# A change to a kernel

A Trainium2 kernel in raw Bass. Each change is traced through the code before it is run; then its result is given, and at the end why.

## The inputs

From the reference program:

~~~python
kernel_name = 'mk_flamingo_gated_d2_seqx_r4_91c05a'
~~~

The reference program's inputs, by name, type and shape:

~~~text
x: float32 [16, 256, 256]
ctx_1024: float32 [16, 256, 256]
g_xattn: float32 [2]
g_ffn: float32 [2]
L0_xattn_W_q: float32 [256, 1024]
L0_xattn_W_k: float32 [256, 64]
L0_xattn_W_v: float32 [256, 64]
L0_xattn_W_o: float32 [1024, 256]
L0_ffn_U1: float32 [256, 64]
L0_ffn_V1: float32 [64, 1024]
L0_ffn_b1: float32 [1024]
L0_ffn_U2: float32 [1024, 64]
L0_ffn_V2: float32 [64, 256]
L0_ffn_b2: float32 [256]
L1_xattn_Wq: float32 [256, 256]
L1_xattn_bq: float32 [256]
L1_xattn_Wk: float32 [256, 256]
L1_xattn_bk: float32 [256]
L1_xattn_Wv: float32 [256, 256]
L1_xattn_bv: float32 [256]
L1_ffn_w_gate: float32 [1024, 256]
L1_ffn_w_up: float32 [1024, 256]
L1_ffn_w_down: float32 [256, 1024]
~~~

## The kernel

This version passes the check below. Parts that the changes do not touch are left out, as marked.

~~~python
from contextlib import ExitStack
import concourse.bass as bass
from concourse import mybir
F32 = mybir.dt.float32
F32R = mybir.dt.float32r
BF16 = mybir.dt.bfloat16
ALU = mybir.AluOpType
ACT = mybir.ActivationFunctionType
AXX = mybir.AxisListType.X
P = 128
LN_EPS = 1e-5
CLIP = 1e-5
# ... lines 13 to 15 left out
def nth(n):
    return n + CREDIT
def flamingo(nc, x, ctx, g_xattn, g_ffn, Wq0, Wk0, Wv0, Wo0, U1, V1, b1, U2, V2, b2,
             Wq1, bq1, Wk1, bk1, Wv1, bv1, Wg, Wu, Wd, out):
    NB, SEQ, D = x.shape
    DK = Wk0.shape[1]
    PAIRS = Wq0.shape[1] // (2 * DK)
    FF = V1.shape[1]
    TB = SEQ // P
    KD = D // P
    KF = FF // P
    NT = NB * TB
    assert (SEQ, D, DK, PAIRS) == (256, 256, 64, 8) and NB % 2 == 0
    with ExitStack() as whole:
        def sb(name, shape, dt=F32, scope=whole):
            return scope.enter_context(nc.sbuf_tensor(name, shape, dt))
        def sem(name):
            return whole.enter_context(nc.semaphore(name))
        bank = [whole.enter_context(nc.psum_tensor(f"bank{i}", [P, 512], F32)) for i in range(8)]
        x_all = sb("x_all", [P, NT, D])
        ident = sb("ident", [P, P])
# ... lines 37 to 40 left out
        pool_goes, dve_goes, sp_goes = sem("pool_goes"), sem("dve_goes"), sem("sp_goes")
        def counted(name):
            s = sem(name)
            credits.append(s)
            return s
        const_done, const_mask = sem("const_done"), sem("const_mask")
        gates_in, gates_done = sem("gates_in"), sem("gates_done")
        w_in = [sem(f"w_in{i}") for i in range(4)]
        w_high, w_low = sem("w_high"), sem("w_low")
        def split_weights(block, parts, high_sem, low_sem, high0, low0, extra_sync=None, extra_act=None):
            @block.sync
            def _(sp):
                for loads, raw, high, low, landed in parts:
                    for dst, src in loads:
                        sp.dma_start(dst, src).then_inc(landed, 16)
                if extra_sync:
                    extra_sync(sp)
            @block.scalar
            def _(act):
                if extra_act:
                    extra_act(act)
                for loads, raw, high, low, landed in parts:
                    act.wait_ge(landed, 16 * len(loads))
                    act.activation(high, raw, ACT.Copy).then_inc(high_sem, 1)
            @block.vector
            def _(dve):
                for i, (loads, raw, high, low, landed) in enumerate(parts):
                    dve.wait_ge(high_sem, high0 + i + 1)
                    dve.tensor_tensor(low, raw, high.bitcast(F32), ALU.subtract).then_inc(low_sem, 1)
# ... lines 70 to 103 stand in the diff
                act.wait_ge(gates_in, 32)
                act.activation(gates[:, :], gates[:, :], ACT.Tanh).then_inc(gates_done, 1)
            @block.gpsimd
            def _(pool):
                pool.memset(ident[:, :], 0.0).then_inc(const_done, 1)
                pool.memset(mask[:, :], 0.0).then_inc(const_done, 1)
                pool.memset(half[:, :], -0.5).then_inc(const_done, 1)
                pool.wait_ge(const_done, 3)
                pool.affine_select(out=ident[:, :], in_=ident[:, :], compare_op=ALU.not_equal, fill=1.0,
                                   base=0, pattern=[[-1, P]], channel_multiplier=1).then_inc(const_done, 1)
                pool.affine_select(out=mask[:, P:2 * P], in_=mask[:, P:2 * P], compare_op=ALU.is_ge, fill=MASKED,
                                   base=0, pattern=[[-1, P]], channel_multiplier=1).then_inc(const_done, 1)
                pool.wait_ge(const_done, 5)
                pool.tensor_copy(ident16[:, :], ident[:, :]).then_inc(const_mask, 1)
# ... lines 118 to 128 stand in the diff
        stats6 = sb("stats6", [P, TB, 6], F32, p1)
        meanvar = sb("meanvar", [P, TB, 2], F32, p1)
        vare = sb("vare", [P, TB], F32, p1)
        rstd = sb("rstd", [P, TB], F32, p1)
# ... lines 133 to 138 stand in the diff
        rowsum = sb("rowsum", [P, 8, TB], F32, p1)
        rowinv = sb("rowinv", [P, 8, TB], F32, p1)
        BLK = 3 * P
        probs = sb("probs", [P, 8, BLK], F32, p1)
        probsT = sb("probsT", [P, 2, 2, BLK], F32, p1)
        oH, oL = (sb(n, [P, 2, SEQ], F32R, p1) for n in ("oH", "oL"))
        q_bank, s_bank, pT_bank, o_bank, wo_bank, prep_bank = (
            bank[0], bank[1:3], bank[3:5], bank[5], bank[6], bank[7])
        NPAIR = NB * PAIRS
        def there(b0, p):
            return not isinstance(b0, int) or 0 <= b0 * PAIRS + p < NPAIR
        def loop(eng, step):
            for r in range(-5, 1):
                step(0, r)
            with eng.Fori(0, NB // 2 - 1) as it:
                for r in range(1, 2 * PAIRS + 1):
                    step(it * 2, r)
            for r in range(1, 2 * PAIRS + 1):
# ... lines 157 to 166 stand in the diff
                def load(b, par):
                    if not isinstance(b, int) or b >= 2:
                        sp.wait_ge(stats_done, nth(b - 1))
                        sp.wait_ge(cT_mm, nth(b - 1))
                    sp.dma_start(x_all[:, bass.ds(b * TB, TB), :],
                                 x[bass.ds(b, 1), :, :].rearrange("a (t p) d -> p (a t) d", p=P)).then_inc(x_in[par], 16)
                    sp.dma_start(ctx_sb[:, par, :, :],
                                 ctx[bass.ds(b, 1), :, :].rearrange("a (t p) d -> p (a t) d", p=P)).then_inc(ctx_in[par], 16)
                load(0, 0)
                load(1, 1)
                with sp.Fori(1, NB // 2) as it:
# ... lines 178 to 180 left out
            def _(pool):
                def root(b):
                    pool.wait_ge(stats_done, nth(b + 1))
                    pool.sem_inc(pool_goes, 1)
                    pool.tensor_scalar(vare[:, :], meanvar[:, :, 1], LN_EPS, 1.0, ALU.add, ALU.mult).then_inc(var_eps, 1)
                    pool.wait_ge(var_eps, nth(b + 1))
                    pool.tensor_tensor(rstd[:, :], vare[:, :], half[:, 0:TB], ALU.pow).then_inc(rstd_done, 1)
                def normalise(b0, p, h):
                    r = (2 * p + h) % 8
                    pool.wait_ge(inv_done, nth(b0 * PAIRS + p + 1))
                    pool.sem_inc(pool_goes, 1)
                    pool.tensor_scalar(probs[:, r, 0:P], probs[:, r, 0:P], rowinv[:, r, 0:1], 1.0, ALU.mult, ALU.mult)
# ... lines 193 to 203 stand in the diff
            @block.scalar
            def _(act):
                def xT(b, par):
                    act.wait_ge(xT_mm, nth(b + 1))
                    act.activation(xTH[:, par, :, :], prep_bank[:, :].rearrange("p (k n) -> p k n", k=KD), ACT.Copy).then_inc(xT_high, 1)
                def cT(b):
                    act.wait_ge(cT_mm, nth(b + 1))
# ... lines 211 to 218 stand in the diff
                        rows = slice(h * DK, h * DK + DK)
                        act.activation(q_st[rows, p % 2, h, :], q_bank[rows, 0:SEQ], ACT.Copy,
                                       scale=DK ** -0.5).then_inc(q_high, 1)
                def exp(b0, p, h):
                    g = (b0 * PAIRS + p) * 2 + h
                    r = (2 * p + h) % 8
                    act.wait_ge(max_done, nth(g + 1))
                    act.activation(probs[:, r, 0:P], probs[:, r, 0:P], ACT.Exp, bias=negmax[:, r, 0:1], scale=-1.0,
                                   accum_out=rowsum[:, r, 0:1])
                    act.activation(probs[:, r, P:BLK], probs[:, r, P:BLK], ACT.Exp, bias=negmax[:, r, 1:2], scale=-1.0,
                                   accum_out=rowsum[:, r, 1:2]).then_inc(exp_done, 1)
                def pT(b0, p):
                    act.wait_ge(pT_mm, nth((b0 * PAIRS + p) * 2 + 2))
                    act.activation(probsT[:, p % 2, 1, :], pT_bank[1][:, 0:BLK], ACT.Copy).then_inc(pT_odd, 1)
                def o(b0, p):
# ... lines 234 to 242 stand in the diff
                    if there(b0, r + 5):
# ... lines 244 to 258 stand in the diff
                def stats(b, par):
                    dve.wait_ge(x_in[par], 16 * (b // 2 + 1) if isinstance(b, int) else (b - par) * 8 + 16)
                    dve.wait_ge(xn_done, nth(b))
                    for t in range(TB):
                        dve.bn_stats(stats6[:, t, :], x_all[:, b * TB + t, :])
                    dve.drain()
                    for t in range(TB):
                        i = dve.bn_aggr(meanvar[:, t, :], stats6[:, t, :])
                    i.then_inc(stats_done, 1)
                def layernorm(b):
                    dve.wait_ge(rstd_done, nth(b + 1))
                    dve.wait_ge(xT_mm, nth(b))
                    for t in range(TB):
                        i = dve.tensor_scalar(xn[:, t, :], x_all[:, b * TB + t, :], meanvar[:, t, 0:1], rstd[:, t:t + 1],
                                              ALU.subtract, ALU.mult)
                    i.then_inc(xn_done, 1)
                def low(sem_high, n, dst, src, high, sem_low):
                    dve.wait_ge(sem_high, nth(n))
                    dve.tensor_tensor(dst, src, high.bitcast(F32), ALU.subtract).then_inc(sem_low, 1)
                def xT(b, par):
                    low(xT_high, b + 1, xTL[:, par, :, :], prep_bank[:, :].rearrange("p (k n) -> p k n", k=KD),
                        xTH[:, par, :, :], xT_low)
                def cT(b):
# ... lines 282 to 288 stand in the diff
                        dve.wait_ge(q_high, nth((b0 * PAIRS + p) * 2 + h + 1))
                        dve.scalar_tensor_tensor(out=q_st[other, p % 2, h, :], in0=q_bank[rows, 0:SEQ], scalar=DK ** -0.5,
                                                 in1=q_st[rows, p % 2, h, :].bitcast(F32), op0=ALU.mult,
                                                 op1=ALU.subtract).then_inc(q_low, 1)
                def rowmax(b0, p, h):
                    r = (2 * p + h) % 8
                    u = b0 * PAIRS + p
                    dve.wait_ge(s_mm, nth(u * 2 + h + 1))
                    dve.wait_ge(pT_mm, nth((u - 4) * 2 + h + 1))
# ... lines 298 to 300 left out
                    dve.tensor_tensor_reduce(probs[:, r, P:BLK], s_bank[h][:, SEQ:2 * SEQ], mask[:, :], -1.0, -MASKED * 10,
# ... lines 302 to 306 left out
                def pT(b0, p):
                    dve.wait_ge(pT_mm, nth((b0 * PAIRS + p) * 2 + 1))
                    dve.tensor_copy(probsT[:, p % 2, 0, :], pT_bank[0][:, 0:BLK]).then_inc(pT_even, 1)
                def o(b0, p):
                    low(o_high, b0 * PAIRS + p + 1, oL[:, p % 2, :], o_bank[:, 0:SEQ], oH[:, p % 2, :], o_low)
                def residual(b):
                    dve.wait_ge(wo_mm, nth((b + 1) * PAIRS))
                    dve.scalar_tensor_tensor(out=x_all[:, bass.ds(b * TB, TB), :].rearrange("p t d -> p (t d)"),
                                             in0=wo_bank[:, :], scalar=gates[:, 0:1],
# ... lines 316 to 325 stand in the diff
                    if r % PAIRS == 0 and (not isinstance(b, int) or b >= 1):
# ... lines 327 to 350 stand in the diff
            def _(pe):
                def turn(src, k):
                    for t in range(TB):
                        i = pe.transpose(prep_bank[:, k * SEQ + t * P:k * SEQ + (t + 1) * P], src[:, t, k * P:(k + 1) * P], ident[:, :])
# ... lines 355 to 386 stand in the diff
                    if j == 0:
                        pe.wait_ge(xT_low, nth(b + 1))
                    pe.wait_ge(q_low, nth(2 * u))
                    cols = slice(j * P, (j + 1) * P)
                    n = 0
                    for k in range(KD):
                        for w, c in ((WqH, xTH), (WqL, xTH), (WqH, xTL)):
                            i = pe.matmul(q_bank[:, 0:SEQ], w[:, k, cols], c[:, par, k, :], start=(n == 0), stop=(n == 3 * KD - 1))
                            n += 1
                    i.then_inc(q_mm, 1)
                def scores(b0, p, h):
                    u = b0 * PAIRS + p
                    b, par, j = batch_of(b0, p)
                    if j == 0 and h == 0:
                        pe.wait_ge(kv_low, nth(b + 1))
                    pe.wait_ge(q_low, nth(2 * u + h + 1))
                    pe.wait_ge(max_done, nth(2 * u + h - 1))
                    for t in range(TB):
                        ps = s_bank[h][:, t * SEQ:(t + 1) * SEQ]
                        qt = q_st[:, p % 2, h, t * P:(t + 1) * P]
                        pe.matmul(ps, qt, kH[:, par, :], start=True, stop=False)
                        i = pe.matmul(ps, qt, kL[:, par, :], start=False, stop=True)
                    i.then_inc(s_mm, 1)
                def pT(b0, p, h):
                    u = b0 * PAIRS + p
                    pe.wait_ge(norm_done, nth(2 * u + h + 1))
                    pe.wait_ge((pT_even, pT_odd)[h], nth(u))
                    r = (2 * p + h) % 8
                    for n, c in enumerate((0, P, 2 * P)):
                        i = pe.transpose(pT_bank[h][:, n * P:(n + 1) * P], probs[:, r, c:c + P], ident[:, :])
                    i.then_inc(pT_mm, 1)
                def values(b0, p):
                    u = b0 * PAIRS + p
                    b, par, j = batch_of(b0, p)
# ... lines 421 to 426 stand in the diff
                                          probsT[:, p % 2, h, t * SEQ:t * SEQ + SEQ - t * P], start=(t == 0), stop=(t == 1))
                    i.then_inc(pv_mm, 1)
                def project(b0, p):
                    u = b0 * PAIRS + p
                    b, par, j = batch_of(b0, p)
                    pe.wait_ge(o_low, nth(u + 1))
                    if j == 0:
                        pe.wait_ge(x_done, nth(b))
                    n = 0
                    for t in range(TB):
                        for o, w in ((oH, WoH), (oH, WoL), (oL, WoH)):
                            i = pe.matmul(wo_bank[:, t * D:(t + 1) * D], o[:, p % 2, t * P:(t + 1) * P], w[:, j, :],
                                          start=(j == 0 and n == 0), stop=(j == PAIRS - 1), skip_group_check=True)
# ... lines 440 to 446 stand in the diff
                        scores(b0, r + 4, 0)
                    if there(b0, r + 2):
                        pT(b0, r + 2, 0)
                    if there(b0, r + 4):
                        scores(b0, r + 4, 1)
                    if there(b0, r + 2):
                        pT(b0, r + 2, 1)
                    if there(b0, r + 1):
# ... lines 455 to 469 stand in the diff
        CH = 512
        CT = CH // P
        NC = NT // CT
        p2 = ExitStack()
        U1H, U1L = (sb(n, [P, KD, 2 * R], F32R, p2) for n in ("U1H", "U1L"))
        V1H, V1L = (sb(n, [P, FF], F32R, p2) for n in ("V1H", "V1L"))
        V2H, V2L = (sb(n, [P, D], F32R, p2) for n in ("V2H", "V2L"))
        U2s = sb("U2s", [P, KF, R], F32, p2)
        b1T = sb("b1T", [P, KF], F32, p2)
        gb2 = sb("gb2", [P, D], F32, p2)
        raw = ExitStack()
        U1R = sb("U1R", [P, KD, 2 * R], F32, raw)
        V1R = sb("V1R", [P, FF], F32, raw)
        V2R = sb("V2R", [P, D], F32, raw)
        credits.clear()
        n_stats, n_eps, n_rstd, n_xn, n_bias = (counted(n) for n in ("n_stats", "n_eps", "n_rstd", "n_xn", "n_bias"))
        f_xT, f_xTH, f_xTL = counted("f_xT"), counted("f_xTH"), counted("f_xTL")
        f_p, f_pH, f_pL = counted("f_p"), counted("f_pH"), counted("f_pL")
        f_h, f_gelu, f_q, f_qH, f_qL = (counted(n) for n in ("f_h", "f_gelu", "f_q", "f_qH", "f_qL"))
        f_v, f_res = counted("f_v"), counted("f_res")
        second_credits = list(credits)
        w2_in = [sem(f"w2_in{i}") for i in range(4)]
        b2_scaled = sem("b2_scaled")
        with nc.Block() as block:
            def more_loads(sp):
                sp.dma_start(U2s[:, :, :], U2.rearrange("(j p) r -> p j r", p=P)).then_inc(w2_in[3], 16)
                sp.dma_start(b1T[:, :], b1.rearrange("(j p) -> p j", p=P), allow_slow_non_contiguous=True).then_inc(w2_in[3], 16)
                sp.dma_start(gb2[:, :], b2.partition_broadcast(P)).then_inc(w2_in[3], 16)
            @block.gpsimd
            def _(pool):
# ... lines 500 to 503 left out
            split_weights(block, [
                ([(U1R[:, :, 0:R], wq_view(U1)), (U1R[:, :, R:2 * R], wq_view(U1))],
# ... lines 506 to 508 left out
            ], w_high, w_low, 3, 3, more_loads)
        raw.close()
# ... lines 511 to 530 left out
        def inside(c0, k, n):
            return not isinstance(c0, int) or 0 <= c0 + k < n
        with nc.Block() as block:
            @block.gpsimd
            def _(pool):
# ... lines 536 to 550 left out
            def _(dve):
                def stats(c):
                    dve.wait_ge(n_xn, nth(c))
                    for t in range(CT):
                        dve.bn_stats(fst6[:, t, :], x_all[:, c * CT + t, :])
                    dve.drain()
                    for t in range(CT):
                        i = dve.bn_aggr(fmv[:, t, :], fst6[:, t, :])
                    i.then_inc(n_stats, 1)
                def layernorm(c):
                    dve.wait_ge(n_rstd, nth(c + 1))
                    dve.wait_ge(f_xT, nth(c))
                    for t in range(CT):
                        i = dve.tensor_scalar(fxn[:, t, :], x_all[:, c * CT + t, :], fmv[:, t, 0:1], frs[:, t:t + 1],
                                              ALU.subtract, ALU.mult)
                    i.then_inc(n_xn, 1)
                def step(c0, k):
                    if inside(c0, k - 1, NC):
                        c = c0 + k - 1
                        dve.wait_ge(f_qH, nth(c + 1))
                        dve.tensor_tensor(fqL[:, :], qq_bank[:, :], fqH[:, :].bitcast(F32), ALU.subtract).then_inc(f_qL, 1)
                    if inside(c0, k + 1, NC):
                        layernorm(c0 + k + 1)
# ... lines 574 to 581 left out
                    if inside(c0, k + 2, NC):
                        stats(c0 + k + 2)
                    if inside(c0, k + 1, NC):
                        c = c0 + k + 1
                        for j in range(KD):
                            dve.wait_ge(f_xTH, nth(KD * c + j + 1))
                            dve.tensor_tensor(fxL[:, j, :], x_bank[j][:, :], fxH[:, j, :].bitcast(F32), ALU.subtract).then_inc(f_xTL, 1)
                        dve.wait_ge(f_pH, nth(c + 1))
                        dve.tensor_tensor(fps[R:2 * R, (k + 1) % 2, :], p_bank[R:2 * R, :], fps[R:2 * R, (k + 1) % 2, :].bitcast(F32),
                                          ALU.subtract).then_inc(f_pL, 1)
                loop2(dve, step)
            @block.scalar
            def _(act):
# ... lines 595 to 597 left out
                def step(c0, k):
                    if inside(c0, k - 1, NC):
                        act.wait_ge(f_q, nth(c0 + k))
                        act.activation(fqH[:, :], qq_bank[:, :], ACT.Copy).then_inc(f_qH, 1)
                    for f in range(KF):
                        if inside(c0, k, NC):
                            gelu(c0 + k, f)
                        if f == 5 and inside(c0, k + 1, NC):
                            for j in range(KD):
                                act.wait_ge(f_xT, nth(c0 + k + 2))
                                act.activation(fxH[:, j, :], x_bank[j][:, :], ACT.Copy).then_inc(f_xTH, 1)
                    if inside(c0, k + 1, NC):
                        act.wait_ge(f_p, nth(c0 + k + 2))
                        act.activation(fps[:, (k + 1) % 2, :], p_bank[:, :], ACT.Copy).then_inc(f_pH, 1)
                loop2(act, step)
            @block.tensor
            def _(pe):
                def turn(c):
                    pe.wait_ge(n_xn, nth(c + 1))
                    pe.wait_ge(f_xTL, nth(KD * c))
                    for j in range(KD):
                        for t in range(CT):
                            i = pe.transpose(x_bank[j][:, t * P:(t + 1) * P], fxn[:, t, j * P:(j + 1) * P], ident[:, :])
# ... lines 621 to 630 left out
                def up1(c, par, f):
# ... lines 632 to 634 left out
                    cols = slice(f * P, (f + 1) * P)
                    pe.matmul(h_bank[f % 2][:, :], V1H[:, cols], fps[:, par, :], start=True, stop=False)
                    pe.matmul(h_bank[f % 2][:, :], V1L[:, cols], fps[:, par, :], start=False, stop=True).then_inc(f_h, 1)
                def down2(c, f):
# ... lines 639 to 641 left out
                    for g in (f, f + 1):
                        rows = slice((g % 2) * R, (g % 2) * R + R)
                        i = pe.matmul(qq_bank[rows, :], U2s[:, g, :], fh[:, g % 4, :], start=(g < 2), stop=(g >= KF - 2))
                    if f == KF - 2:
                        i.then_inc(f_q, 1)
                def up2(c):
                    pe.wait_ge(f_qL, nth(c + 1))
                    for j in range(2):
                        pe.wait_ge(f_res, nth(2 * (c - 1) + j + 1))
                        for t in range(2):
                            cols = slice((2 * j + t) * P, (2 * j + t + 1) * P)
# ... lines 653 to 677 left out
        raw = ExitStack()
        w3R = [sb(n, [P, KD, D], F32, raw) for n in ("wq3R", "wk3R", "wv3R")]
        credits.clear()
        m_stats, m_eps, m_rstd, m_xn = (counted(n) for n in ("m_stats", "m_eps", "m_rstd", "m_xn"))
        a_xT, a_xTH, a_xTL, a_cT, a_cTH, a_cTL = (counted(n) for n in ("a_xT", "a_xTH", "a_xTL", "a_cT", "a_cTH", "a_cTL"))
        a_k, a_kH, a_kL, a_q, a_qH, a_qL, a_v, a_vb = (counted(n) for n in ("a_k", "a_kH", "a_kL", "a_q", "a_qH", "a_qL", "a_v", "a_vb"))
        a_s, a_max, a_bias, a_exp, a_inv, a_pT, a_pTs, a_o, a_res = (counted(n) for n in (
            "a_s", "a_max", "a_bias", "a_exp", "a_inv", "a_pT", "a_pTs", "a_o", "a_res"))
        third_credits = list(credits)
        w3_in = [sem(f"w3_in{i}") for i in range(4)]
        c_in = [sem("c_in0"), sem("c_in1")]
        with nc.Block() as block:
            def more_loads(sp):
                sp.dma_start(bqT[:, :], bq1.rearrange("(j p) -> p j", p=P), allow_slow_non_contiguous=True).then_inc(w3_in[3], 16)
                sp.dma_start(bkT[:, :], bk1.rearrange("(j p) -> p j", p=P), allow_slow_non_contiguous=True).then_inc(w3_in[3], 16)
                sp.dma_start(bvB[:, :], bv1.partition_broadcast(P)).then_inc(w3_in[3], 16)
                sp.wait_ge(w3_in[3], 48)
            @block.gpsimd
            def _(pool):
                for s in third_credits:
                    pool.sem_inc(s, CREDIT)
            split_weights(block, [
                ([(w3R[i][:, :, :], wq_view(w))], w3R[i][:, :, :], w3[i][0][:, :, :], w3[i][1][:, :, :], w3_in[i])
                for i, w in enumerate((Wq1, Wk1, Wv1))], w_high, w_low, 6, 6, more_loads)
        raw.close()
# ... lines 703 to 709 left out
        axH, axL, acH, acL = (sb(n, [P, 2, KD, SEQ], F32R, p3) for n in ("axH", "axL", "acH", "acL"))
        akH, akL, aqH, aqL = (sb(n, [P, KD, SEQ], F32R, p3) for n in ("akH", "akL", "aqH", "aqL"))
# ... lines 712 to 716 left out
        ap_ = sb("ap", [P, TB, SEQ], F32, p3)
        apT = sb("apT", [P, TB, SEQ], F32, p3)
        xT_b, cT_b, k_b, q_b, v_b, s_b, pT_b, o_b = bank
        def loop3(eng, step):
            for k in range(-3, 0):
                step(0, k)
            with eng.Fori(0, (NB - 4) // 2) as it:
                for k in range(2):
                    step(it * 2, k)
            for k in range(4):
                step(NB - 4, k)
        def halves(t):
            return t[:, :].rearrange("p (k n) -> p k n", k=2)
        with nc.Block() as block:
            @block.sync
            def _(sp):
                def load(b, par):
                    sp.wait_ge(a_cT, nth(b - 1))
                    sp.dma_start(ctx3[:, par, :, :],
                                 ctx[bass.ds(b, 1), :, :].rearrange("a (t p) d -> p (a t) d", p=P)).then_inc(c_in[par], 16)
                with sp.Fori(0, NB // 2) as it:
# ... lines 738 to 740 left out
            def _(pool):
                def step(b0, k):
                    if inside(b0, k + 3, NB):
# ... lines 744 to 751 left out
            def _(act):
                def step(b0, k):
                    b, par = b0 + k, k % 2
                    if inside(b0, k + 2, NB):
                        act.wait_ge(a_xT, nth(b + 3))
                        act.activation(axH[:, par, :, :], halves(xT_b), ACT.Copy).then_inc(a_xTH, 1)
                        act.wait_ge(a_cT, nth(b + 3))
                        act.activation(acH[:, par, :, :], halves(cT_b), ACT.Copy).then_inc(a_cTH, 1)
                    if inside(b0, k + 1, NB):
                        act.wait_ge(a_k, nth(b + 2))
                        for m in range(KD):
                            act.activation(akH[:, m, :], k_b[:, m * SEQ:(m + 1) * SEQ], ACT.Identity, bias=bkT[:, m:m + 1]).then_inc(a_kH, 1)
                    if inside(b0, k, NB):
                        act.wait_ge(a_pT, nth(b + 1))
                        act.activation(apT[:, :, :], halves(pT_b), ACT.Copy).then_inc(a_pTs, 1)
                    if inside(b0, k + 1, NB):
                        act.wait_ge(a_q, nth(b + 2))
                        for m in range(KD):
                            act.activation(aqH[:, m, :], q_b[:, m * SEQ:(m + 1) * SEQ], ACT.Identity, bias=bqT[:, m:m + 1]).then_inc(a_qH, 1)
                        act.wait_ge(a_bias, nth(b + 2))
                        for t in range(TB):
                            act.activation(ap_[:, t, :], s_b[:, t * SEQ:(t + 1) * SEQ], ACT.Exp, bias=abias[:, t:t + 1],
# ... lines 774 to 776 left out
            def _(dve):
                def low(dst, src, high, done):
                    dve.tensor_tensor(dst, src, high.bitcast(F32), ALU.subtract).then_inc(done, 1)
                def low_biased(n, sem_high, dst, src, bias, high, done):
                    for m in range(KD):
                        dve.wait_ge(sem_high, nth(n + KD))
                        dve.scalar_tensor_tensor(out=dst[:, m, :], in0=src[:, m * SEQ:(m + 1) * SEQ], scalar=bias[:, m:m + 1],
                                                 in1=high[:, m, :].bitcast(F32), op0=ALU.add, op1=ALU.subtract).then_inc(done, 1)
                def step(b0, k):
                    b, par = b0 + k, k % 2
                    if inside(b0, k + 3, NB):
# ... lines 788 to 794 left out
                    if inside(b0, k + 2, NB):
                        dve.wait_ge(a_xTH, nth(b + 3))
                        low(axL[:, par, :, :], halves(xT_b), axH[:, par, :, :], a_xTL)
                        dve.wait_ge(a_cTH, nth(b + 3))
                        low(acL[:, par, :, :], halves(cT_b), acH[:, par, :, :], a_cTL)
                    if inside(b0, k + 1, NB):
                        low_biased(KD * (b + 1), a_kH, akL, k_b, bkT, akH, a_kL)
                        low_biased(KD * (b + 1), a_qH, aqL, q_b, bqT, aqH, a_qL)
                    if inside(b0, k, NB):
# ... lines 804 to 809 left out
                    if inside(b0, k + 1, NB):
                        dve.wait_ge(a_v, nth(b + 2))
                        dve.tensor_tensor(av[:, :, :], halves(v_b), bvB[:, :].unsqueeze(1).to_broadcast([P, TB, D]), ALU.add).then_inc(a_vb, 1)
                    if inside(b0, k + 3, NB):
                        dve.wait_ge(m_rstd, nth(b + 4))
                        dve.wait_ge(a_xT, nth(b + 3))
                        for t in range(TB):
                            i = dve.tensor_scalar(mxn[:, t, :], x_all[:, (b + 3) * TB + t, :], mmv[:, t, 0:1], mrs[:, t:t + 1],
                                                  ALU.subtract, ALU.mult)
                        i.then_inc(m_xn, 1)
                    if inside(b0, k + 1, NB):
# ... lines 821 to 832 left out
            def _(pe):
                def turn(dst, src):
                    for j in range(KD):
                        for t in range(TB):
                            i = pe.transpose(dst[:, j * SEQ + t * P:j * SEQ + (t + 1) * P], src[:, t, j * P:(j + 1) * P], ident[:, :])
                    return i
                def rows(dst, w, aH, aL, done):
                    for m in range(KD):
                        n = 0
                        for j in range(KD):
                            for wp, a in ((w[0], aH), (w[1], aH), (w[0], aL)):
                                i = pe.matmul(dst[:, m * SEQ:(m + 1) * SEQ], wp[:, j, m * P:(m + 1) * P], a[:, j, :],
# ... lines 845 to 847 left out
                def by_token(dst, aH, aL, wH, wL, done):
                    for t in range(TB):
                        n = 0
                        for j in range(KD):
                            for a, w in ((aH, wH), (aH, wL), (aL, wH)):
                                i = pe.matmul(dst[:, t * SEQ:(t + 1) * SEQ], a[:, j, t * P:(t + 1) * P], w[:, j, :],
# ... lines 854 to 856 left out
                def step(b0, k):
                    b, par = b0 + k, k % 2
                    nxt = 1 - par
                    if inside(b0, k + 2, NB):
# ... lines 861 to 863 left out
                        pe.wait_ge(c_in[par], 16 * ((b + 2) // 2 + 1) if isinstance(b, int) else (b0 + 2 + k - par) * 8 + 16)
                        pe.wait_ge(a_cTL, nth(b + 2))
                        turn(cT_b, ctx3[:, par, :, :]).then_inc(a_cT, 1)
                    if inside(b0, k + 1, NB):
                        pe.wait_ge(a_cTL, nth(b + 2))
                        pe.wait_ge(a_kL, nth(KD * (b + 1)))
                        rows(k_b, w3[1], acH[:, nxt, :, :], acL[:, nxt, :, :], a_k)
                    if inside(b0, k, NB):
                        pe.wait_ge(a_exp, nth(TB * (b + 1)))
                        pe.wait_ge(a_pTs, nth(b))
                        for j in range(TB):
                            for t in range(TB):
                                i = pe.transpose(pT_b[:, j * SEQ + t * P:j * SEQ + (t + 1) * P], ap_[:, t, j * P:(j + 1) * P], ident[:, :])
                        i.then_inc(a_pT, 1)
                    if inside(b0, k + 1, NB):
                        pe.wait_ge(a_xTL, nth(b + 2))
                        pe.wait_ge(a_qL, nth(KD * (b + 1)))
                        rows(q_b, w3[0], axH[:, nxt, :, :], axL[:, nxt, :, :], a_q)
                    if inside(b0, k, NB):
# ... lines 883 to 890 left out
                    if inside(b0, k + 1, NB):
# ... lines 892 to 905 left out
        raw = ExitStack()
        w4R = [sb(n, [P, 2048], F32, raw) for n in ("wgR", "wuR", "wdR")]
        w4T = [sb(n, [P, 2048], BF16, raw) for n in ("wgQ", "wuQ", "wdQ")]
        part = sb("part", [P, 3], F32, raw)
        wscale = sb("wscale", [P, 3], F32, raw)
        ones = sb("ones", [P, P], F32, raw)
        w4_in = [sem(f"w4_in{i}") for i in range(3)]
        t_part, t_tot, t_mean, t_quant, t_turn, t_ones = (sem(n) for n in ("t_part", "t_tot", "t_mean", "t_quant", "t_turn", "t_ones"))
        credits.clear()
        z_stats, z_eps, z_rstd, z_xn, z_max, z_dq, z_qa, z_qb = (counted(n) for n in (
            "z_stats", "z_eps", "z_rstd", "z_xn", "z_max", "z_dq", "z_qa", "z_qb"))
        z_dq0, z_h2, z_nm, z_rd = (counted(n) for n in ("z_dq0", "z_h2", "z_nm", "z_rd"))
        z_xT, z_xTs, z_g, z_u, z_silu, z_h, z_hmax, z_hdq = (counted(n) for n in (
            "z_xT", "z_xTs", "z_g", "z_u", "z_silu", "z_h", "z_hmax", "z_hdq"))
        z_ha, z_hb, z_hT, z_hTs, z_d, z_res = (counted(n) for n in ("z_ha", "z_hb", "z_hT", "z_hTs", "z_d", "z_res"))
        fourth_credits = list(credits)
        with nc.Block() as block:
            @block.sync
            def _(sp):
                for i, w in enumerate((Wg, Wu, Wd)):
                    sp.dma_start(w4R[i][:, :].rearrange("p (j n) -> p j n", n=w.shape[1]),
                                 w.rearrange("(j p) n -> p j n", p=P)).then_inc(w4_in[i], 16)
            @block.gpsimd
            def _(pool):
# ... lines 930 to 934 left out
            def _(dve):
# ... lines 936 to 951 left out
            def _(pe):
# ... lines 953 to 964 left out
            def _(act):
                for i, dst in enumerate((WgT, WuT, WdT)):
                    act.wait_ge(t_turn, i + 1)
                    flat = dst[:, :, :].rearrange("p a b -> p (a b)")
                    for n in range(2):
                        act.activation(flat[:, n * 1024:(n + 1) * 1024], bank[2 * i + n][:, :].bitcast(BF16), ACT.Copy)
        raw.close()
# ... lines 972 to 985 left out
        stored = [sem("stored0"), sem("stored1")]
# ... lines 987 to 995 left out
        with nc.Block() as block:
            @block.gpsimd
            def _(pool):
# ... lines 999 to 1023 left out
            def _(act):
                def step(i0, k):
# ... lines 1026 to 1040 left out
                    if inside(i0, k - 1, NT):
                        act.wait_ge(z_hT, nth(i))
                        act.wait_ge(z_d, nth(i - 1))
                        act.activation(zhT[:, :, :], hT_bank[:, :].bitcast(BF16).rearrange("p (k n) -> p k n", k=KF), ACT.Copy).then_inc(z_hTs, 1)
                loop4(act, step)
            @block.vector
            def _(dve):
# ... lines 1048 to 1102 left out
            def _(pe):
# ... lines 1104 to 1136 left out
            def _(sp):
                out_v = out.rearrange("b (t p) d -> p (b t) d", p=P)
                def store(b, half_, before):
                    sp.wait_ge(z_res, nth(TB * (b + 1)))
                    sp.sem_inc(sp_goes, 1)
                    if before is not None:
                        sp.wait_ge(stored[half_], before)
                    sp.dma_start(out_v[:, bass.ds(b * TB, TB), :], x_all[:, bass.ds(b * TB, TB), :]).then_inc(stored[half_], 16)
                store(0, 0, None)
                store(1, 1, None)
                with sp.Fori(1, NB // 2) as it:
                    store(it * 2, 0, it * 16)
                    store(it * 2 + 1, 1, it * 16)
                sp.wait_ge(stored[0], 16 * (NB // 2))
                sp.wait_ge(stored[1], 16 * (NB // 2))
# ... lines 1152 to 1171 left out
~~~

## The check

Each version is built for the chip and then run in the instruction-level simulator with its race detector on. The run must end, and the outputs must be finite and agree with the reference within bounds. A version can fail by a data race, a semaphore race, a deadlock, NaN or inf, wrong values, a read of memory that it has not written, or a refusal by the build. The simulator fills memory that was never written with NaN and refuses most reads of bytes that still belong to an earlier tile.

## Change 1, to the kernel above

~~~diff
--- before.py
+++ after.py
@@ -70,34 +70,29 @@
         p1 = ExitStack()
         WqH, WqL = (sb(n, [P, KD, 2 * DK * PAIRS], F32R, p1) for n in ("WqH", "WqL"))
         WoH, WoL = (sb(n, [P, PAIRS, D], F32R, p1) for n in ("WoH", "WoL"))
-        WkH, WkL = (sb(n, [P, KD, 2 * DK], F32R, p1) for n in ("WkH", "WkL"))
-        Wv = sb("Wv", [P, KD, DK], F32, p1)
+        WkvH, WkvL = (sb(n, [P, KD, 2 * DK], F32R, p1) for n in ("WkvH", "WkvL"))
         mask = sb("mask", [P, 2 * P], F32, p1)
         raw = ExitStack()
         WqR = sb("WqR", [P, KD, 2 * DK * PAIRS], F32, raw)
         WoR = sb("WoR", [P, PAIRS, D], F32, raw)
-        WkR = sb("WkR", [P, KD, 2 * DK], F32, raw)
+        WkvR = sb("WkvR", [P, KD, 2 * DK], F32, raw)
         x_in = [sem("x_in0"), sem("x_in1")]
         ctx_in = [sem("ctx_in0"), sem("ctx_in1")]
         stats_done, var_eps, rstd_done, xn_done = (counted(n) for n in (
             "stats_done", "var_eps", "rstd_done", "xn_done"))
         xT_mm, xT_high, xT_low = counted("xT_mm"), counted("xT_high"), counted("xT_low")
         cT_mm, cT_high, cT_low = counted("cT_mm"), counted("cT_high"), counted("cT_low")
-        kv_mm, kv_high, kv_low = counted("kv_mm"), counted("kv_high"), counted("kv_low")
+        kv_mm, kv_high, kv_low, v_mm, v_done = (counted(n) for n in ("kv_mm", "kv_high", "kv_low", "v_mm", "v_done"))
         q_mm, q_high, q_low = counted("q_mm"), counted("q_high"), counted("q_low")
         s_mm, max_done, exp_done, inv_done, norm_done = (counted(n) for n in (
             "s_mm", "max_done", "exp_done", "inv_done", "norm_done"))
         pT_mm, pT_even, pT_odd = counted("pT_mm"), counted("pT_even"), counted("pT_odd")
         pv_mm, o_high, o_low = counted("pv_mm"), counted("o_high"), counted("o_low")
         wo_mm, x_done = counted("wo_mm"), counted("x_done")
-        wv_in = sem("wv_in")
         first_credits = list(credits)
         def wq_view(w):
             return w.rearrange("(k p) n -> p k n", p=P)
         with nc.Block() as block:
-            def more_loads(sp):
-                sp.dma_start(Wv[:, :, :], wq_view(Wv0)).then_inc(wv_in, 16)
-                sp.wait_ge(wv_in, 16)
             def tanh_gates(act):
                 act.dma_start(gates[:, 0:2], g_xattn.partition_broadcast(P)).then_inc(gates_in, 16)
                 act.dma_start(gates[:, 2:4], g_ffn.partition_broadcast(P)).then_inc(gates_in, 16)
@@ -118,11 +113,11 @@
                 for s in first_credits:
                     pool.sem_inc(s, CREDIT)
             split_weights(block, [
-                ([(WkR[:, :, 0:DK], wq_view(Wk0)), (WkR[:, :, DK:2 * DK], wq_view(Wk0))],
-                 WkR[:, :, :], WkH[:, :, :], WkL[:, :, :], w_in[0]),
+                ([(WkvR[:, :, 0:DK], wq_view(Wk0)), (WkvR[:, :, DK:2 * DK], wq_view(Wv0))],
+                 WkvR[:, :, :], WkvH[:, :, :], WkvL[:, :, :], w_in[0]),
                 ([(WqR[:, :, :], wq_view(Wq0))], WqR[:, :, :], WqH[:, :, :], WqL[:, :, :], w_in[1]),
                 ([(WoR[:, :, :], wq_view(Wo0))], WoR[:, :, :], WoH[:, :, :], WoL[:, :, :], w_in[2]),
-            ], w_high, w_low, 0, 0, more_loads, tanh_gates)
+            ], w_high, w_low, 0, 0, None, tanh_gates)
         raw.close()
         ctx_sb = sb("ctx_sb", [P, 2, TB, D], F32, p1)
         xn = sb("xn", [P, TB, D], F32, p1)
@@ -133,6 +128,7 @@
         xTH, xTL = (sb(n, [P, 2, KD, SEQ], F32R, p1) for n in ("xTH", "xTL"))
         cTH, cTL = (sb(n, [P, KD, SEQ], F32R, p1) for n in ("cTH", "cTL"))
         kH, kL = (sb(n, [P, 2, SEQ], F32R, p1) for n in ("kH", "kL"))
+        vT_sb = sb("vT_sb", [P, SEQ], F32, p1)
         v_sb = sb("v_sb", [P, 2, TB * DK], F32, p1)
         q_st = sb("q_st", [P, 2, 2, SEQ], F32R, p1)
         negmax = sb("negmax", [P, 8, TB], F32, p1)
@@ -157,10 +153,9 @@
                 step(NB - 2, r)
         def batch_of(b0, p):
             return b0 + p // PAIRS, (p // PAIRS) % 2, p % PAIRS
-        def next_batch(b0, p):
-            b, par, j = batch_of(b0, p)
-            ok = not isinstance(b, int) or b + 1 < NB
-            return b + 1, 1 - par, ok and there(b0, p)
+        def ahead(b0, r, n):
+            b, par, _ = batch_of(b0, r)
+            return b + n, (par + n) % 2, not isinstance(b, int) or 0 < b + n < NB
         with nc.Block() as block:
             @block.sync
             def _(sp):
@@ -193,11 +188,11 @@
                     pool.tensor_scalar(probs[:, r, P:BLK], probs[:, r, P:BLK], rowinv[:, r, 1:2], 1.0,
                                        ALU.mult, ALU.mult).then_inc(norm_done, 1)
                 def step(b0, r):
-                    nb, _, ok = next_batch(b0, r)
                     if there(b0, r + 3):
                         normalise(b0, r + 3, 0)
                         normalise(b0, r + 3, 1)
-                    if r % PAIRS == 0 and ok:
+                    nb, _, ok = ahead(b0, r, 2)
+                    if r % PAIRS == 4 and ok:
                         root(nb)
                 root(0)
                 loop(pool, step)
@@ -211,8 +206,13 @@
                     act.activation(cTH[:, :, :], prep_bank[:, :].rearrange("p (k n) -> p k n", k=KD), ACT.Copy).then_inc(cT_high, 1)
                 def kv(b, par):
                     act.wait_ge(kv_mm, nth(b + 1))
-                    act.activation(kH[:, par, :], prep_bank[:, 0:SEQ], ACT.Copy)
-                    act.activation(v_sb[:, par, :], prep_bank[:, SEQ:SEQ + TB * DK], ACT.Copy).then_inc(kv_high, 1)
+                    for h in range(2):
+                        act.activation(kH[h * DK:(h + 1) * DK, par, :], prep_bank[0:DK, 0:SEQ], ACT.Copy)
+                    act.wait_ge(v_mm, nth(b))
+                    act.activation(vT_sb[DK:P, :], prep_bank[DK:P, 0:SEQ], ACT.Copy).then_inc(kv_high, 1)
+                def v(b, par):
+                    act.wait_ge(v_mm, nth(b + 1))
+                    act.activation(v_sb[:, par, :], prep_bank[:, SEQ:SEQ + TB * DK], ACT.Copy).then_inc(v_done, 1)
                 def q(b0, p):
                     act.wait_ge(q_mm, nth(b0 * PAIRS + p + 1))
                     for h in range(2):
@@ -234,9 +234,17 @@
                     act.wait_ge(pv_mm, nth(b0 * PAIRS + p + 1))
                     act.activation(oH[:, p % 2, :], o_bank[:, 0:SEQ], ACT.Copy).then_inc(o_high, 1)
                 def step(b0, r):
-                    nb, npar, ok = next_batch(b0, r)
+                    nb, npar, ok = ahead(b0, r, 1)
                     if there(b0, r):
                         o(b0, r)
+                    if ok and r % PAIRS == 1:
+                        cT(nb)
+                    if ok and r % PAIRS == 2:
+                        xT(nb, npar)
+                    if ok and r % PAIRS == 3:
+                        kv(nb, npar)
+                    if ok and r % PAIRS == 4:
+                        v(nb, npar)
                     if there(b0, r + 3):
                         exp(b0, r + 3, 0)
                         exp(b0, r + 3, 1)
@@ -244,15 +252,10 @@
                         q(b0, r + 5)
                     if there(b0, r + 2):
                         pT(b0, r + 2)
-                    if ok and r % PAIRS == 1:
-                        xT(nb, npar)
-                    if ok and r % PAIRS == 2:
-                        cT(nb)
-                    if ok and r % PAIRS == 3:
-                        kv(nb, npar)
+                cT(0)
                 xT(0, 0)
-                cT(0)
                 kv(0, 0)
+                v(0, 0)
                 loop(act, step)
             @block.vector
             def _(dve):
@@ -282,7 +285,11 @@
                     low(cT_high, b + 1, cTL[:, :, :], prep_bank[:, :].rearrange("p (k n) -> p k n", k=KD),
                         cTH[:, :, :], cT_low)
                 def kv(b, par):
-                    low(kv_high, b + 1, kL[:, par, :], prep_bank[:, 0:SEQ], kH[:, par, :], kv_low)
+                    dve.wait_ge(kv_high, nth(b + 1))
+                    for h in range(2):
+                        rows = slice(h * DK, h * DK + DK)
+                        i = dve.tensor_tensor(kL[rows, par, :], prep_bank[0:DK, 0:SEQ], kH[0:DK, par, :].bitcast(F32), ALU.subtract)
+                    i.then_inc(kv_low, 1)
                 def q(b0, p):
                     for h in range(2):
                         rows, other = slice(h * DK, h * DK + DK), slice((1 - h) * DK, (1 - h) * DK + DK)
@@ -316,10 +323,17 @@
                                              in1=x_all[:, bass.ds(b * TB, TB), :].rearrange("p t d -> p (t d)"),
                                              op0=ALU.mult, op1=ALU.add).then_inc(x_done, 1)
                 def step(b0, r):
-                    nb, npar, ok = next_batch(b0, r)
+                    nb, npar, ok = ahead(b0, r, 1)
+                    second, spar, some = ahead(b0, r, 2)
                     b = b0 + r // PAIRS
                     if there(b0, r):
                         o(b0, r)
+                    if ok and r % PAIRS == 1:
+                        cT(nb)
+                    if ok and r % PAIRS == 2:
+                        xT(nb, npar)
+                    if ok and r % PAIRS == 3:
+                        kv(nb, npar)
                     if there(b0, r + 4):
                         rowmax(b0, r + 4, 0)
                         rowmax(b0, r + 4, 1)
@@ -327,24 +341,18 @@
                         residual(b - 1)
                     if there(b0, r + 3):
                         inverse(b0, r + 3)
-                    if ok and r % PAIRS == 1:
-                        layernorm(nb)
+                    if some and r % PAIRS == 6:
+                        layernorm(second)
                     if there(b0, r + 5):
                         q(b0, r + 5)
                     if there(b0, r + 2):
                         pT(b0, r + 2)
-                    if ok and r % PAIRS == 0:
-                        stats(nb, npar)
-                    if ok and r % PAIRS == 1:
-                        xT(nb, npar)
-                    if ok and r % PAIRS == 2:
-                        cT(nb)
-                    if ok and r % PAIRS == 3:
-                        kv(nb, npar)
+                    if some and r % PAIRS == 4:
+                        stats(second, spar)
                 stats(0, 0)
                 layernorm(0)
+                cT(0)
                 xT(0, 0)
-                cT(0)
                 kv(0, 0)
                 loop(dve, step)
             @block.tensor
@@ -355,32 +363,31 @@
                     return i
                 def xT(b):
                     pe.wait_ge(xn_done, nth(b + 1))
-                    pe.wait_ge(kv_low, nth(b))
+                    pe.wait_ge(cT_low, nth(b + 1))
                     for k in range(KD):
                         i = turn(xn, k)
                     i.then_inc(xT_mm, 1)
                 def cT(b, par):
                     pe.wait_ge(ctx_in[par], 16 * (b // 2 + 1) if isinstance(b, int) else (b - par) * 8 + 16)
-                    pe.wait_ge(xT_low, nth(b + 1))
+                    pe.wait_ge(v_done, nth(b))
                     for k in range(KD):
                         i = turn(ctx_sb[:, par, :, :], k)
                     i.then_inc(cT_mm, 1)
                 def kv(b):
                     pe.wait_ge(cT_low, nth(b + 1))
+                    pe.wait_ge(xT_low, nth(b + 1))
                     n = 0
                     for k in range(KD):
-                        for w, c in ((WkH, cTH), (WkL, cTH), (WkH, cTL)):
-                            pe.matmul(prep_bank[:, 0:SEQ], w[:, k, :], c[:, k, :], start=(n == 0), stop=(n == 3 * KD - 1))
+                        for w, c in ((WkvH, cTH), (WkvL, cTH), (WkvH, cTL)):
+                            i = pe.matmul(prep_bank[:, 0:SEQ], w[:, k, :], c[:, k, :], start=(n == 0), stop=(n == 3 * KD - 1))
                             n += 1
+                    i.then_inc(kv_mm, 1)
+                def v(b):
+                    pe.wait_ge(kv_high, nth(b + 1))
                     for t in range(TB):
-                        n = 0
-                        for k in range(KD):
-                            for c in (cTH, cTL):
-                                i = pe.matmul(prep_bank[:, SEQ + t * DK:SEQ + (t + 1) * DK],
-                                              c[:, k, t * P:(t + 1) * P].bitcast(F32), Wv[:, k, :],
-                                              start=(n == 0), stop=(n == 2 * KD - 1))
-                                n += 1
-                    i.then_inc(kv_mm, 1)
+                        i = pe.matmul(prep_bank[:, SEQ + t * DK:SEQ + (t + 1) * DK], vT_sb[DK:P, t * P:(t + 1) * P],
+                                      ident[DK:P, DK:P], start=True, stop=True)
+                    i.then_inc(v_mm, 1)
                 def q(b0, p):
                     u = b0 * PAIRS + p
                     b, par, j = batch_of(b0, p)
@@ -421,6 +428,8 @@
                     pe.wait_ge(pT_even, nth(u + 1))
                     pe.wait_ge(pT_odd, nth(u + 1))
                     pe.wait_ge(o_low, nth(u))
+                    if j == 0:
+                        pe.wait_ge(v_done, nth(b + 1))
                     for t in range(TB):
                         for h in range(2):
                             i = pe.matmul(o_bank[h * DK:(h + 1) * DK, t * P:SEQ], v_sb[:, par, t * DK:(t + 1) * DK],
@@ -440,7 +449,7 @@
                             n += 1
                     i.then_inc(wo_mm, 1)
                 def step(b0, r):
-                    nb, npar, ok = next_batch(b0, r)
+                    nb, npar, ok = ahead(b0, r, 1)
                     if there(b0, r + 5):
                         q(b0, r + 5)
                     if there(b0, r + 4):
@@ -455,15 +464,18 @@
                         values(b0, r + 1)
                     if there(b0, r):
                         project(b0, r)
+                    if ok and r % PAIRS == 0:
+                        cT(nb, npar)
                     if ok and r % PAIRS == 1:
                         xT(nb)
                     if ok and r % PAIRS == 2:
-                        cT(nb, npar)
+                        kv(nb)
                     if ok and r % PAIRS == 3:
-                        kv(nb)
+                        v(nb)
+                cT(0, 0)
                 xT(0)
-                cT(0, 0)
                 kv(0)
+                v(0)
                 loop(pe, step)
         p1.close()
         R = U1.shape[1]
~~~

### Trace

1. Hunks in order.
- Weights: `WkH/WkL` and `Wv` give way to `WkvH/WkvL/WkvR` [128, 2, 128]; columns 0:64 load `Wk0`, 64:128 load `Wv0`. `wv_in` and `more_loads` go; counted semaphores `v_mm`, `v_done` come.
- New SBUF tensor `vT_sb` [128, 256] fp32.
- `next_batch` becomes `ahead(b0, r, n)`, ok when `0 < b + n < NB`.
- Pool: `root(b+2)` at `r % 8 == 4`.
- ACT `kv`: two half copies into `kH`, a wait on `v_mm`, a copy into `vT_sb`; new `v`; prep calls move ahead of `exp`, order cT, xT, kv, v.
- DVE `kv`: two half subtracts; cT, xT, kv at r%8 = 1, 2, 3; `stats` at 4, `layernorm` at 6, two batches ahead.
- PE: `xT` waits on `cT_low` (was `kv_low`), `cT` on `v_done` (was `xT_low`), `kv` adds `xT_low`; new `v` waits on `kv_high`; `values` waits on `v_done`; prep at r%8 = 0 to 3.

2. Credits and loads. `v_mm` and `v_done` are made before `first_credits = list(credits)`, so both receive `CREDIT`. Part 0 still has two loads and `act.wait_ge(landed, 16 * len(loads))` is 32. `if extra_sync:` accepts `None`. Both halves of `WkvR` are written before the split reads them.

3. `ahead` by hand. PAIRS = 8. Prologue r = -5..0 with b0 = 0: r = -5 gives b = -1, r%8 = 3, n = 1 gives 0, not ok. r = -4 gives r%8 = 4; n = 1 not ok, n = 2 gives batch 1, `spar` = (1+2)%2 = 1: `stats(1)`, `root(1)`. r = -2: `layernorm(1)`. r = 0: PE `cT(1, 1)`. First loop trip: r = 1 PE `xT(1)`, r = 2 `kv(1)`, r = 3 `v(1)`; ACT one step behind each; r = 4 `stats(2)`, r = 8 `cT(2)`, r = 12 `stats(3)`, r = 16 `cT(3)`. The last dynamic trip has b0 = NB-4: r = 12 gives batch NB-1 for `stats`, r = 16 gives `cT(NB-1)`, both in range. Tail b0 = NB-2: r = 1..3 prepare NB-1, r = 4 gives `second` = NB, refused. Each batch is prepared once, so every counter rises by one per batch.

4. Cycle through the loads? `load(2)` waits `stats_done` and `cT_mm` at nth(1) by the printed formula at the least for batch 2's predecessor count, nth(b-1); both are met after batch 0's prologue. `stats(2)` at r = 4 then finds `x_in[0]` at 32. `load(b)` overwrites `ctx_sb[:, par]` after `cT_mm` nth(b-1), which is `cT(b-2)` done. PE `xT(1)` needs `cT_low` nth(2): DVE `cT(1)` at r = 1 needs ACT `cT(1)` at r = 1, which needs PE r = 0. ACT `o(r)` before it needs `values(r)` from PE step r-1. `layernorm(b)` waits `xT_mm` nth(b), made at r%8 = 1, five steps before. Every wait points to an earlier step or an earlier line, so no cycle forms.

5. Values. `prep_bank[0:64, 0:256]` is K transposed, `[64:128, 0:256]` is V transposed. `kH` gets K on both halves; `kL` gets K minus `kH[0:DK]` on both halves, the layout the old duplicated `Wk0` gave. `v`: lhsT `vT_sb[64:128, t*128:(t+1)*128]` (64 × 128) against `ident[64:128, 64:128]` yields [128 tokens, 64] at columns 256+64t, 256:384 in all, which ACT `v` reads whole. Both operands start at partition 64, the output at 0. `start=True` clears bits, not data, and each matmul overwrites its own columns. `vT_sb[0:DK]` is never read.

6. New operands. DVE `kv` has one PSUM input and one SBUF input, both at partition 0; the output starts at 64 for h = 1, the form of the DVE `q` line with `out=q_st[other…]`. Whether ScalarE may write partitions 64:128 from an input at 0:64, the Trainium skill does not say; this stays open as a build risk. `vT_sb` adds 1 KiB and `Wv` frees 512 bytes; the total cannot be formed.

7. Is `kH` complete when DVE reads it? `kv_high` rides on the third ACT instruction, the `vT_sb` copy. The Trainium skill, "PSUM — Partial Sum Buffer", gives ScalarE a strict FIFO queue, and DVE waits on that later increment. `vT_sb` reuse is held by `act.wait_ge(v_mm, nth(b))`, which is `v(b-1)` done. `values` at j = 0 now waits for `v_done` nth(b+1), which covers `v_sb`.

8. Who touches `prep_bank` after `kv_high` rises? For b = 0:
- DVE: `dve.wait_ge(kv_high, nth(b + 1))`, then two reads of `prep_bank[0:DK, 0:SEQ]`, then `kv_low`.
- PE: `pe.wait_ge(kv_high, nth(b + 1))`, then matmuls into `prep_bank[:, SEQ + t * DK:…]`, all 128 partitions.
The same increment releases both. `v` has no wait on `kv_low`; the PE instruction before `v(0)` is `kv(0)`, and the first `kv_low` wait comes later, in `scores`. Nor does DVE wait on `v_mm`. `prep_bank` is one [128, 512] fp32 bank; columns 0:256 and 256:384 are disjoint, but partitions 0:64 are shared, quadrants 0 and 1. The Trainium skill, "PSUM — Partial Sum Buffer", states that a TensorE write and a VectorE read in one bank and quadrant collide even at different addresses. The old code ran the V matmuls before `kv_mm`, so no reader was live. The question does not close: two engines meet unordered on bank 7 in the prologue.

9. ACT `v(0)` reads `prep_bank[:, 256:384]` after `v_mm` nth(1) alone. That chain runs back to `kv_high`, not `kv_low`, so this read is also unordered against the DVE read of the bank; the same page counts read against read.

10. The removed `kv_low` wait, at the byte level. PE `cT(1)` overwrites `prep_bank[:, 0:512]` after `v_done` nth(1), which says nothing of DVE `kv(0)`. But `scores(0, 0, 0)` at r = -4 executes `pe.wait_ge(kv_low, nth(1))` before `cT(1)` at r = 0. In general `kv(b+1)` at r%8 = 3 is awaited by `scores` at r%8 = 4, ahead of `cT` at r%8 = 0. That line orders the overwrite. `xT` waits `cT_low`, `kv` waits `xT_low`, and each low follows its high, so those overwrites are held too. `cT(b)` of ACT rewrites `cTH` after `cT_mm`, which follows `v_done` nth(b) and so `kv(b-1)`.

11. Statistics buffers. `stats(b)` waits `xn_done` nth(b), so `meanvar` is free; `root(b)` follows `stats_done` nth(b+1) and so `layernorm(b-1)`'s read of `rstd`; `xn` is held by `xT_mm` nth(b).

12. Weighing. Counts, schedule and values hold. The unordered pair of step 8 exists on every schedule, from batch 0's prologue; step 9 follows it. The overlap is by bank and quadrant, not by byte, so a pass is possible only if disjoint columns go unflagged; a build refusal from step 6 is a smaller possibility. The forecast is a PSUM bank conflict on `prep_bank` between PE `v(0)` and DVE `kv(0)`.

Verdict before the run: it fails with a data race (chance of passing: 17 in 100).

### Result

The version failed with a data race.

~~~text
PsumBankConflict: PSUM bank conflict (core 0): PE WRITE(bank7) and the earlier DVE READ(bank7) both use PSUM bank 7, partitions 0-31, and nothing orders them: the earlier instruction is DVE instruction #13 and engine PE is only synchronized with DVE instructions through #11.
Prior Instruction I-1189 : DVE TensorTensor out=[dt.float32r@kL_set+32768:[[512, 64], [1, 256]]] in=[dt.float32@bank7_set:[[512, 64], [1, 256]], dt.float32@kH_set:[[512, 64], [1, 256]]] op=AluOpType.subtract  update:S[kv_low]++1
Current Instruction I-2196 :  PE Matmult wait:S[kv_high]>=65 out=[dt.float32@bank7_set+256:[[512, 128], [1, 64]]] in=[dt.float32@ident_set+8256:[[128, 64], [1, 64]], dt.float32@vT_sb_set+16384:[[256, 64], [1, 128]]] start_tensor_calc=True stop_tensor_calc=True tile_size=(64, 128) tile_position=(64, 0) 
~~~

## Trying a fix

Step 8 found this fault: I-1189, DVE `kv(0)` reading `bank7` for `kL`, and I-2196, PE `v(0)` writing `bank7`, both follow `kv_high` at 65. PE knows DVE only through #11; the read is #13. PE must also await `kv_low`, which also settles step 9.

~~~diff
--- before.py
+++ after.py
@@ -385,4 +385,5 @@
                 def v(b):
                     pe.wait_ge(kv_high, nth(b + 1))
+                    pe.wait_ge(kv_low, nth(b + 1))
                     for t in range(TB):
                         i = pe.matmul(prep_bank[:, SEQ + t * DK:SEQ + (t + 1) * DK], vT_sb[DK:P, t * P:(t + 1) * P],
~~~

`kv_low` rises with the second subtract, so both DVE reads end before `v` writes the bank; ACT `v` follows through `v_mm`. DVE `kv` needs only `kv_mm`, issued one PE step earlier, and `o`, whose values also came one step earlier, so no cycle forms. No count or space changes. A second fault hidden behind the first, in left-out lines or the new schedule, remains possible but is less likely than a pass. Chance of passing: 88 in 100.

The patched version passed the check.

The run confirms that a `kv_low` wait in `v` orders the reported pair; it does not test the line on a chip, where it was not run. It cures the fault and gives up the overlap of the V turn with DVE's subtracts, the fault itself. The `kv_high` wait above the new line then adds no order, since DVE raises `kv_low` only after its own wait for that count. "DVE `kv` needs only `kv_mm`" is false: ACT `kv` also waits on `v_mm` at `nth(b)`, already met.

## Why change 1 failed

The Trainium skill, "PSUM — Partial Sum Buffer", gives the rule: two engines may not use one bank and 32-partition quadrant at once, even at different columns. Before the change the V matmuls ran ahead of `kv_mm`, so ScalarE and DVE began to read the bank after its last write. A chip would be harmed when the accesses overlap: the same page reports `PSUM_COLLISION` and mostly wrong reads.

The trace in hindsight. Step 8 decided it and named the reported pair and bank. One statement is false: step 4's "Every wait points to an earlier step or an earlier line". Pool `root` waits on `stats_done`, raised by DVE `stats` in the same step, `r % PAIRS == 4`; the conclusion of no cycle was not contradicted. Step 4 also rested on left-out lines, `inverse` and the body of the load loop. Step 6's doubt is settled for the build: the partition-shifting ScalarE copy was accepted; on a chip, not run. The patched version keeps step 7's lines and passed, which speaks only for the simulator. Step 9's pair was not reported.

To carry over. When a change splits a matmul stage so that TensorE writes a PSUM bank again while the earlier result is still being read out, check that the new write waits on the last reader of that bank and quadrant, not merely on the producer of its own input. Disjoint columns do not separate the accesses. The rule covers any two of TensorE, ScalarE and VectorE on that bank and quadrant, two reads included.
